# A change to a kernel

A Trainium2 kernel in raw Bass for eight cores. Each change is traced through the code before it is run; then its result is given, and at the end why.

## The inputs

From the reference program:

~~~python
kernel_name = 'mk_seq_postln_d1_jaxref_1024_f4214c'
def setup_inputs(seed: int = 0):
    np.random.seed(seed)
    _w = jnp.asarray
    def _L0_attn_setup():
        import jax, jax.numpy as jnp
        import numpy as np
        INV_SQRT2 = 0.7071067811865476
        def _haar_wavedec(x, level):
            details = []
            a = x
            for _ in range(level):
                e, o = (a[:, :, 0::2, :], a[:, :, 1::2, :])
                details.append((e - o) * INV_SQRT2)
                a = (e + o) * INV_SQRT2
            return [a] + details[::-1]
        def _haar_idwt_step(a, d):
            e = (a + d) * INV_SQRT2
            o = (a - d) * INV_SQRT2
            B, H, Lh, Dh = a.shape
            return jnp.stack([e, o], axis=3).reshape(B, H, 2 * Lh, Dh)
        key = jax.random.key(seed)
        ks = jax.random.split(key, 6)
        B, L, D, H, M = (8, 4096, 1024, 16, 3)
        Dh = D // H
        return {'query': jax.random.normal(ks[0], (B, L, D), jnp.float32), 'W_qkv': jax.random.normal(ks[1], (3 * D, D), jnp.float32) * 0.02, 'b_qkv': jnp.zeros((3 * D,), jnp.float32), 'W_out': jax.random.normal(ks[2], (D, D), jnp.float32) * 0.02, 'b_out': jnp.zeros((D,), jnp.float32), 'weight_q': jax.random.normal(ks[3], (H, M, Dh), jnp.float32), 'weight_v': jax.random.normal(ks[4], (H, M, Dh), jnp.float32)}
    _L0_attn_in = _L0_attn_setup()
    def _L0_ffn_setup():
        import jax, jax.numpy as jnp
        import numpy as np
        DIM = 1024
        HIDDEN = 3072
        SCALE = 1.0 / 127.0
        def _dequant(w_int, dtype):
            return w_int.astype(dtype) * jnp.asarray(SCALE, dtype)
        key = jax.random.key(seed)
        k_x, k_g, k_u, k_d = jax.random.split(key, 4)
        x = jax.random.normal(k_x, (4, 2048, DIM), dtype=jnp.float32)
        w_gate = jax.random.randint(k_g, (HIDDEN, DIM), -127, 128, dtype=jnp.int32)
        w_up = jax.random.randint(k_u, (HIDDEN, DIM), -127, 128, dtype=jnp.int32)
        w_down = jax.random.randint(k_d, (DIM, HIDDEN), -127, 128, dtype=jnp.int32)
        return {'x': x, 'w_gate': w_gate, 'w_up': w_up, 'w_down': w_down}
    _L0_ffn_in = _L0_ffn_setup()
    _d = {
        "L0_attn_query": _L0_attn_in["query"],
        "L0_attn_W_qkv": _L0_attn_in["W_qkv"],
        "L0_attn_b_qkv": _L0_attn_in["b_qkv"],
        "L0_attn_W_out": _L0_attn_in["W_out"],
        "L0_attn_b_out": _L0_attn_in["b_out"],
        "L0_attn_weight_q": _L0_attn_in["weight_q"],
        "L0_attn_weight_v": _L0_attn_in["weight_v"],
        "L0_ffn_w_gate": _L0_ffn_in["w_gate"],
        "L0_ffn_w_up": _L0_ffn_in["w_up"],
        "L0_ffn_w_down": _L0_ffn_in["w_down"],
    }
    _x0 = _d["L0_attn_query"]
    _d["L0_attn_query"] = jax.random.normal(jax.random.fold_in(jax.random.key(seed), 1), (2, 8192, 1024), dtype=_x0.dtype)
    del _x0
    return _d
~~~

## The kernel

This version passes the check below. Parts that the changes do not touch are left out, as marked.

~~~python
import numpy as np
import concourse.bass as bass
import concourse.mybir as mybir
from concourse.bass_utils import run_bass_kernel_spmd
F32 = mybir.dt.float32
BF16 = mybir.dt.bfloat16
I32 = mybir.dt.int32
I8 = mybir.dt.int8
U8 = mybir.dt.uint8
AF = mybir.ActivationFunctionType
ALU = mybir.AluOpType
NCORES = 8
D = 1024
TOK = 2048
NCH = 8
NG = 4
TG = 512
HCN = 24
NQ = 12
S_DEQ = 1.0 / 127.0
S_DEQ2 = S_DEQ * S_DEQ
EPS = 1e-5
NT = 16
NY = 3
NINV = 6
NB = 32
# ... lines 27 to 29 left out
BLOCKS = ([(0, 0), (1, 0), (0, 1), (1, 1)] + [(c, u) for c in range(2, NCH) for u in (0, 1)]
          + [(c, u) for c in range(NCH) for u in (2, 3)])
def _tiles(ap_):
    return ap_.rearrange("p (t i) -> p t i", i=128)
def _wout_bank(t, n):
    return (4 if t <= 6 else (4, 0, 2)[t % 3]) + n
def _down_bank(t, n):
    return (4, 2, 0)[(t % 8) % 3] + n
GU_ORDER = ("M5g", "N2g", "M5u", "N2u", "M1g", "M3g", "Q4g", "M1u", "M7g", "N6g", "M3u", "Q4u", "M7u", "N6u")
GU_A = {"g": 6, "u": 2}
GU_B = {"g": 7, "u": 3}
GU_C = {"g": 4, "u": 0}
GU_D = {"g": 5, "u": 1}
HO = tuple(range(0, 11)) + tuple(range(12, 23)) + (11, 23)
def _gu_done(j, name):
    return 14 * j + GU_ORDER.index(name) + 1
def _build_nc():
    nc = bass.Bass("TRN2", target_bir_lowering=False)
    xn_d = nc.dram_tensor("xn", [TOK, D], F32, kind="ExternalInput").ap()
    wq_d = nc.dram_tensor("wq", [NCH, 128, 8 * 128], F32, kind="ExternalInput").ap()
    wv_d = nc.dram_tensor("wv", [NCH, 128, 8 * 128], F32, kind="ExternalInput").ap()
    wo_d = nc.dram_tensor("wo", [NCH, 128, D], F32, kind="ExternalInput").ap()
    wgu_d = nc.dram_tensor("wgu", [NQ, 128, 8 * 512], I8, kind="ExternalInput").ap()
    wd_d = nc.dram_tensor("wd", [128, HCN * D], I8, kind="ExternalInput").ap()
    wfeat_d = nc.dram_tensor("wfeat", [128, NCH * 6], F32, kind="ExternalInput").ap()
    biasp_d = nc.dram_tensor("biasp", [128, NCH * 2], F32, kind="ExternalInput").ap()
    bout_d = nc.dram_tensor("bout", [1, D], F32, kind="ExternalInput").ap()
    y_d = nc.dram_tensor("y", [TOK, D], F32, kind="ExternalOutput").ap()
    AB = 212800
    _resv = nc.alloc_sbuf_tensor("resv", [128, AB], U8)
    BASE = nc.lookup_mloc(_resv).addr
    def at32(name, off, n):
        return nc.alloc_sbuf_tensor_at(name, [128, n], F32, offset=BASE + off).ap()
    def at16(name, off, n):
        return nc.alloc_sbuf_tensor_at(name, [128, n], BF16, offset=BASE + off).ap()
    cons = at32("t_cons", 0, 16)
    bias = at32("t_bias", 64, 16)
# ... lines 67 to 78 left out
    wd = at16("t_wd", o_h + 49152, HCN * D)
# ... lines 80 to 84 left out
    x1n = at16("t_x1n", o_x1n, NT * D)
    xh = at16("t_xh", o_x1n, 2 * NCH * 1024).rearrange("p (s k t) -> p s k t", k=NCH, t=1024)
    o_w = o_x1n + 32768
    wslot = [at16("t_w0", o_w, 7168), at16("t_w1", o_w + 14336, 7168)]
    slab = at16("t_slab", o_w, 16 * 1024)
    o_t = o_w + 28672
    tx = [at16(f"t_tx{i}", o_t + 4096 * i, 2048).rearrange("p (k t) -> p k t", t=TG) for i in range(3)]
    qb = at16("t_q", o_t + 4096, 4 * TG)
    pr = at16("t_p", o_t + 8192, 2 * 1024)
    o_s = o_t + 12288
    sg = [at32(f"t_sg{i}", o_s + 2048 * i, TG) for i in range(4)]
    a2 = at16("t_a2", o_s, 256).rearrange("p (t i) -> p t i", i=32)
    a1 = at16("t_a1", o_s + 512, 512).rearrange("p (t i) -> p t i", i=64)
    wo = at16("t_wo", o_s + 4096, NCH * D)
    yb = at32("t_yb", o_s + 8192, NY * D)
    haar = at16("t_haar", o_s + 20480, 128)
    assert o_s + 20480 + 256 <= AB
    def xblk(kb, gi):
        return x1T[:, 4 * kb:4 * kb + 4, TG * gi:TG * (gi + 1)]
    x_form = {"M5": xblk(1, 1), "N2": xblk(0, 0), "M1": tx[0], "M3": tx[1], "Q4": tx[2],
              "M7": xblk(1, 0), "N6": xblk(0, 1)}
    w_at = {"M5": 0, "M3": 1, "Q4": 2, "N6": 3, "M7": 4, "N2": 5, "M1": 6}
    def part(j, i):
        o = D * ((1, 2, 0), (0, 1, 2))[j // NQ][i // 2] + TG * (i % 2)
        return yb[:, o:o + TG]
    def w_form(j, m, u):
        o = 1024 * w_at[m] + 512 * u
        return wslot[j % 2][:, o:o + 512]
    pb = [nc.alloc_psum_tensor(f"pb{i}", [128, 512], F32).ap() for i in range(8)]
    S = nc.alloc_semaphore
# ... lines 115 to 127 left out
    s_mix = S("mix_step")
# ... lines 129 to 131 left out
    s_y1 = S("y1")
    s_bn = S("bn_part")
# ... lines 134 to 142 left out
    s_gu = S("gate_up")
    s_p5 = S("m5_copy")
    s_cp = S("corner_copy")
    s_w = S("w_pre")
    s_z = S("z_copy")
    s_fin = S("gate_up_final")
    s_silu = S("silu")
    s_h = S("hidden")
    s_wd = S("wdload")
    s_dn = S("down")
    s_y2 = S("y2")
    s_yn = S("y_norm")
    s_yst = [S(f"ystore{i}") for i in range(NY)]
    def ybt(t):
        return yb[:, D * (t % NY):D * (t % NY + 1)]
    def xrt(t):
        return xr[:, D * t:D * (t + 1)]
    def xbft(t):
        return xbf[:, D * (t % 4):D * (t % 4 + 1)]
    def slabt(c, si):
        return slab[:, 1024 * (2 * c + si):1024 * (2 * c + si + 1)]
    def q_buf(b):
        return _tiles(qb[:, TG * (b % 4):TG * (b % 4 + 1)])
    def p_buf(c):
        return _tiles(pr[:, 1024 * (c % 2):1024 * (c % 2 + 1)])
    def sync_prog(e):
        def x_load(t):
            e.dma_start(out=xrt(t), in_=xn_d[128 * t:128 * (t + 1), :]).then_inc(s_x[t], 16)
# ... lines 171 to 199 left out
    def pool_prog(e):
        e.memset(cons[:, 0:1], EPS).then_inc(s_memset, 1)
        e.memset(cons[:, 2:3], -0.5).then_inc(s_half, 1)
        def slab_load(c):
            e.dma_start(out=slabt(c, 0), in_=wq_d[c]).then_inc(s_slab[2 * c], 16)
            e.dma_start(out=slabt(c, 1), in_=wv_d[c]).then_inc(s_slab[2 * c + 1], 16)
        def haar_diag(n, cols, pattern, off, sign):
            e.wait_ge(s_haar, n)
            e.affine_select(out=cols, in_=cols, pattern=pattern, compare_op=ALU.not_equal, fill=sign,
                            base=-off, channel_multiplier=1).then_inc(s_haar, 1)
        def wo_load(kk):
            e.dma_start(out=wo[:, D * kk:D * (kk + 1)], in_=wo_d[kk]).then_inc(s_wo[kk], 16)
        def bias_add(t):
            e.wait_ge(s_x[t], 16)
            e.wait_ge(s_cast, t + 1)
            e.dma_start(out=xrt(t), in_=bout_d.to_broadcast([128, D]),
                        accum_op=ALU.add).then_inc(s_xb[t], 16)
        def wgu_load(j):
            w = wslot[j % 2]
            if j < 2:
                e.wait_ge(s_proj, (48, 60)[j])
            else:
                e.wait_ge(s_gu, _gu_done(j - 2, "Q4u"))
            e.dma_start(out=w[:, 0:3072], in_=wgu_d[j % NQ][:, 0:3072]).then_inc(s_wgu[j % 2], 16)
            if j >= 2:
                e.wait_ge(s_gu, _gu_done(j - 2, "N6u"))
            e.dma_start(out=w[:, 3072:4096], in_=wgu_d[j % NQ][:, 3072:4096]).then_inc(s_wgu[j % 2], 16)
        def rstd_pool(L):
            e.wait_ge(s_ag, L + 1)
            e.tensor_scalar(out=rs[:, L % 2:L % 2 + 1], in0=mv[:, 2 * (L % 2) + 1:2 * (L % 2) + 2], scalar1=EPS,
                            scalar2=None, op0=ALU.add).then_inc(s_rs, 1)
            e.wait_ge(s_rs, 2 * L + 1)
            e.tensor_tensor(out=rs[:, L % 2:L % 2 + 1], in0=rs[:, L % 2:L % 2 + 1], in1=cons[:, 2:3],
                            op=ALU.pow).then_inc(s_rs, 1)
        slab_load(0)
        e.memset(haar, 0.0).then_inc(s_haar, 1)
        for k in range(2):
            haar_diag(1 + k, haar[:, 64:128], [[-1, 64]], 64 * k, 1.0 - 2.0 * k)
# ... lines 238 to 255 left out
        rstd_pool(11)
        def wd_load(q):
            e.wait_ge(s_wout, 2 * NT)
            if q < 2:
                e.wait_ge(s_x1, NT)
            e.dma_start(out=wd[:, 6 * D * q:6 * D * (q + 1)],
                        in_=wd_d[:, 6 * D * q:6 * D * (q + 1)]).then_inc(s_wd, 16)
        for j in range(2, 2 * NQ):
            wgu_load(j)
            if j in (4, 6, 8, 10):
                rstd_pool(10 + j // 2)
            if j in (2, 3):
                wd_load(j)
            elif j in (11, 12):
                wd_load(j - 11)
    def tensor_prog(e):
        def haar_mm(t):
            e.wait_ge(s_cast, t + 1)
            for i in range(2):
                k = 2 * t + i
                if k >= 4:
                    e.wait_ge(s_hev, k - 3)
                for kk in range(4):
                    f = 128 * (4 * i + kk)
                    mm = e.matmul(pb[4 + k % 4][:, 128 * kk:128 * (kk + 1)], xbft(t)[:, f:f + 128], haar,
                                  start=True, stop=True, skip_group_check=True)
                mm.then_inc(s_hm, 1)
        def proj(b):
            c, u = BLOCKS[b]
# ... lines 285 to 297 left out
        def wout_mm(t, n, ks):
            for kk in ks:
                mm = e.matmul(pb[_wout_bank(t, n)], mix[:, kk * TOK + 128 * t:kk * TOK + 128 * (t + 1)],
                              wo[:, D * kk + TG * n:D * kk + TG * (n + 1)],
                              start=(kk == 0), stop=(kk == 7), skip_group_check=True)
            return mm
# ... lines 304 to 347 left out
        def product(j, name):
            m, u = name[0:2], name[2]
            if m == "M5":
                bank, opens = GU_A[u], True
            elif m == "N2":
                bank, opens = GU_B[u], True
            elif m == "M3":
                bank, opens = GU_A[u], False
            elif m == "Q4":
                bank, opens = GU_B[u], False
            elif m == "N6":
                bank, opens = GU_D[u], False
            else:
                bank, opens = GU_C[u], False
            w = w_form(j, m, 0 if u == "g" else 1)
            x = x_form[m]
            for kk in range(4):
                mm = e.matmul(pb[bank], w[:, 128 * kk:128 * (kk + 1)], x[:, kk, :],
                              start=(opens and kk == 0), stop=(kk == 3), skip_group_check=True)
            mm.then_inc(s_gu, 1)
        def quad(j):
            hh, q = j // NQ, j % NQ
            if q == 0:
                e.wait_ge(s_x1D, 128 * (hh + 1))
                if hh == 1:
                    e.wait_ge(s_y2, 15)
            else:
                e.wait_ge(s_silu, 4 * j)
            e.wait_ge(s_wf, 3 * j + 2)
            product(j, "M5g")
            product(j, "N2g")
            if q == 0:
                if hh == 0:
                    e.wait_ge(s_y1, 30)
                else:
                    e.wait_ge(s_y2, 15)
            else:
                e.wait_ge(s_cp, 4 * j)
            product(j, "M5u")
            if q == 0 and hh == 1:
                e.wait_ge(s_y2, 16)
            product(j, "N2u")
            e.wait_ge(s_w, 2 * j + 1)
            e.wait_ge(s_wf, 3 * j + 3)
            if q == 0:
                e.wait_ge(s_xt, 5 * hh + 2)
            product(j, "M1g")
            product(j, "M3g")
            if q == 0:
                e.wait_ge(s_xt, 5 * hh + 3)
            product(j, "Q4g")
            e.wait_ge(s_w, 2 * j + 2)
            product(j, "M1u")
            if q == 0:
                e.wait_ge(s_xt, 5 * hh + 4)
            e.wait_ge(s_z, 2 * j + 1)
            product(j, "M7g")
            if q == 0:
                e.wait_ge(s_xt, 5 * hh + 5)
            product(j, "N6g")
            product(j, "M3u")
            product(j, "Q4u")
            e.wait_ge(s_z, 2 * j + 2)
            product(j, "M7u")
            product(j, "N6u")
        for hh in range(2):
            for q in range(NQ):
                quad(NQ * hh + q)
            if hh == 0:
                e.wait_ge(s_wd, 64)
            for tt in range(8):
                t = 8 * hh + tt
                for n in range(2):
                    if tt >= 3:
                        e.wait_ge(s_y2, 2 * (t - 3) + n + 1)
                    elif tt == 0 and n == 0:
                        e.wait_ge(s_silu, 4 * NQ * (hh + 1))
                    for i, hc in enumerate(HO):
                        if tt == 0 and n == 0:
                            if i == 0:
                                e.wait_ge(s_h, 4 * NQ * (hh + 1) - 4)
                            if i == HCN - 2:
                                e.wait_ge(s_h, 4 * NQ * (hh + 1))
                        mm = e.matmul(pb[_down_bank(t, n)],
                                      h[:, hc * 1024 + 128 * tt:hc * 1024 + 128 * (tt + 1)],
                                      wd[:, D * hc + TG * n:D * hc + TG * (n + 1)],
                                      start=(i == 0), stop=(i == HCN - 1))
                    mm.then_inc(s_dn, 1)
    def scalar_prog(e):
        def haar_evict(t):
            for i in range(2):
                k = 2 * t + i
                e.wait_ge(s_hm, k + 1)
                e.activation(out=xh[:, t // 8, 4 * i:4 * i + 4, 128 * (t % 8):128 * (t % 8 + 1)],
                             in_=_tiles(pb[4 + k % 4]), func=AF.Copy, bias=0.0, scale=1.0).then_inc(s_hev, 1)
        def q_evict(b):
            c = BLOCKS[b][0]
# ... lines 445 to 449 left out
            e.activation(out=dst[:, :, 0:16], in_=src[:, :, 0:16], func=AF.Identity,
                         bias=bq8[:, c:c + 1], scale=al3[:, c, 0:1]).then_inc(s_q, 1)
            e.activation(out=dst[:, :, 16:32], in_=src[:, :, 16:32], func=AF.Copy,
                         bias=0.0, scale=al3[:, c, 1:2]).then_inc(s_q, 1)
# ... lines 454 to 457 left out
        def rstd(L):
            e.wait_ge(s_ag, L + 1)
            e.activation(out=rs[:, L % 2:L % 2 + 1], in_=mv[:, 2 * (L % 2) + 1:2 * (L % 2) + 2], func=AF.Ln,
                         bias=cons[:, 0:1], scale=1.0).then_inc(s_rs, 1)
            e.wait_ge(s_rs, 2 * L + 1)
            e.activation(out=rs[:, L % 2:L % 2 + 1], in_=rs[:, L % 2:L % 2 + 1], func=AF.Exp,
                         bias=0.0, scale=-0.5).then_inc(s_rs, 1)
# ... lines 465 to 486 left out
        def m5_copy(j, i):
            e.wait_ge(s_gu, _gu_done(j, "M5" + "gu"[i]))
            if j == 0:
                e.wait_ge(s_wout, 2 * NT)
            elif j == NQ:
                e.wait_ge(s_yst[0], 32)
            else:
                e.wait_ge(s_w, 2 * j - 1 + i)
            e.activation(out=part(j, i), in_=pb[GU_A["gu"[i]]], func=AF.Copy, bias=0.0, scale=1.0).then_inc(s_p5, 1)
        def corner_copy(j, i):
            u = "gu"[i // 2]
            e.wait_ge(s_gu, _gu_done(j, ("M3", "Q4")[i % 2] + u))
            if j == 0:
                e.wait_ge(s_wout, 2 * NT)
            elif j == NQ:
                e.wait_ge(s_yst[1 + i // 2], 48)
            else:
                e.wait_ge(s_fin, 4 * j - 3 + (1, 0, 3, 2)[i])
                if i >= 2:
                    e.wait_ge(s_h, 4 * j - 5 + i)
            e.activation(out=part(j, 2 + i), in_=pb[(GU_A, GU_B)[i % 2][u]], func=AF.Copy,
                         bias=0.0, scale=1.0).then_inc(s_cp, 1)
        def z_copy(j, i):
            u = "gu"[i]
            e.wait_ge(s_gu, _gu_done(j, "M1" + u))
            if i == 1 and j > 0:
                e.wait_ge(s_h, 4 * j)
            if j == 0:
                e.wait_ge(s_y1, 32 - 4 * i)
            elif j == NQ:
                e.wait_ge(s_y2, 16)
            e.activation(out=pb[GU_D[u]], in_=pb[GU_C[u]], func=AF.Copy, bias=0.0, scale=-1.0).then_inc(s_z, 1)
        def silu(j, i, bank):
            if j > 0:
                e.wait_ge(s_h, 4 * (j - 1) + i + 1)
            e.activation(out=sg[i], in_=pb[bank], func=AF.Silu, bias=0.0, scale=S_DEQ).then_inc(s_silu, 1)
        for hh in range(2):
            for q in range(NQ):
                j = NQ * hh + q
                m5_copy(j, 0)
# ... lines 527 to 538 left out
                e.wait_ge(s_fin, 4 * j + 2)
                silu(j, 3, GU_D["g"])
                corner_copy(j, 3)
            for tt in range(8):
                if NT + 8 * hh + tt != NT + 7:
                    rstd(NT + 8 * hh + tt)
    def vector_prog(e):
        def cast(t):
            e.wait_ge(s_x[t], 16)
            if t >= 4:
                e.wait_ge(s_hm, 2 * (t - 3))
            e.tensor_copy(xbft(t), xrt(t)).then_inc(s_cast, 1)
        def alphas():
            e.wait_ge(s_wfeat, 16)
            for j, cst in ((0, C_L3), (1, C_L3), (2, C_L2)):
                e.scalar_tensor_tensor(out=al3[:, :, j], in0=wf3[:, :, j], scalar=cst,
                                       in1=wf3[:, :, 3 + j], op0=ALU.mult, op1=ALU.mult).then_inc(s_alpha, 1)
            e.wait_ge(s_bias, 16)
            e.tensor_scalar(out=bv8, in0=bias3[:, :, 1], scalar1=8.0, scalar2=None,
                            op0=ALU.mult).then_inc(s_alpha, 1)
            e.wait_ge(s_alpha, 4)
            e.scalar_tensor_tensor(out=bq8, in0=bias3[:, :, 0], scalar=8.0, in1=al3[:, :, 0],
                                   op0=ALU.mult, op1=ALU.mult).then_inc(s_alpha, 1)
        def qv_product(b):
            c, u = BLOCKS[b]
# ... lines 564 to 574 left out
        def inverse(c, half):
            p = p_buf(c)
            n = NINV * (8 * half + c)
            e.wait_ge(s_pv, 2 * (BLOCKS.index((c, 2 * half + 1)) + 1))
            e.tensor_tensor(out=a2[:, :, 0:16], in0=p[:, :, 0:16], in1=p[:, :, 16:32],
                            op=ALU.add).then_inc(s_mix, 1)
            e.tensor_tensor(out=a2[:, :, 16:32], in0=p[:, :, 0:16], in1=p[:, :, 16:32],
                            op=ALU.subtract).then_inc(s_mix, 1)
            e.wait_ge(s_mix, n + 2)
            e.tensor_tensor(out=a1[:, :, 0:32], in0=a2, in1=p[:, :, 32:64], op=ALU.add).then_inc(s_mix, 1)
            e.tensor_tensor(out=a1[:, :, 32:64], in0=a2, in1=p[:, :, 32:64], op=ALU.subtract).then_inc(s_mix, 1)
            m = _tiles(mix[:, c * TOK + 1024 * half:c * TOK + 1024 * (half + 1)])
            e.wait_ge(s_mix, n + 4)
            e.tensor_tensor(out=m[:, :, 0:64], in0=a1, in1=p[:, :, 64:128], op=ALU.add).then_inc(s_mix, 1)
            e.tensor_tensor(out=m[:, :, 64:128], in0=a1, in1=p[:, :, 64:128], op=ALU.subtract).then_inc(s_mix, 1)
        def yt(L):
            return xrt(L) if L < NT else ybt(L)
        def bn_half(L, n, done):
            st = bst[:, 12 * (L % 2):12 * (L % 2 + 1)]
            e.wait_ge(done, 2 * (L % NT) + n + 1)
            e.bn_stats(out=st[:, 6 * n:6 * (n + 1)], in_=yt(L)[:, TG * n:TG * (n + 1)]).then_inc(s_bn, 1)
        def bn_join(L):
            e.wait_ge(s_bn, 2 * L + 2)
            e.bn_aggr(out=mv[:, 2 * (L % 2):2 * (L % 2 + 1)], in_=bst[:, 12 * (L % 2):12 * (L % 2 + 1)]).then_inc(s_ag, 1)
        def stats(L, done):
            for n in range(2):
                bn_half(L, n, done)
            bn_join(L)
        def normalise(L, dst, lo, hi, done):
            if lo == 0:
                e.wait_ge(s_rs, 2 * L + 2)
            e.tensor_scalar(out=dst, in0=yt(L)[:, lo:hi], scalar1=mv[:, 2 * (L % 2):2 * (L % 2) + 1],
                            scalar2=rs[:, L % 2:L % 2 + 1], op0=ALU.subtract, op1=ALU.mult).then_inc(done, 1)
        def x1_norm(t):
            normalise(t, x1n[:, D * t:D * (t + 1)], 0, D, s_x1)
        def y_norm(t):
            normalise(NT + t, ybt(NT + t), 0, D, s_yn)
        def w_sum(j, i):
            w = wslot[j % 2].rearrange("p (s f) -> p s f", f=1024)
            if i == 0:
                e.wait_ge(s_wgu[j % 2], 32 * (j // 2 + 1))
                if j >= 2:
                    e.wait_ge(s_gu, _gu_done(j - 2, "N6u"))
                e.tensor_tensor(out=w[:, 4:6], in0=w[:, 0:4:3], in1=w[:, 2:3].to_broadcast([128, 2, 1024]),
                                op=ALU.add).then_inc(s_wf, 1)
            elif i == 1:
                e.wait_ge(s_wf, 3 * j + 1)
                e.tensor_tensor(out=w[:, 0:4:3], in0=w[:, 0:4:3], in1=w[:, 1:2].to_broadcast([128, 2, 1024]),
                                op=ALU.add).then_inc(s_wf, 1)
            else:
                e.tensor_tensor(out=w[:, 6], in0=w[:, 1], in1=w[:, 2], op=ALU.subtract).then_inc(s_wf, 1)
        def x_sum(hh, i):
            e.wait_ge(s_x1D, 128 * (hh + 1))
            if i >= 3:
                e.wait_ge(s_xt, 5 * hh + i)
            out, a, b = ((tx[0], xblk(0, 0), xblk(1, 1)), (tx[1], xblk(0, 1), xblk(1, 1)),
                         (tx[2], xblk(1, 0), xblk(0, 0)), (xblk(1, 0), xblk(1, 0), xblk(1, 1)),
                         (xblk(0, 1), xblk(0, 0), xblk(0, 1)))[i]
            e.tensor_tensor(out=out, in0=a, in1=b, op=ALU.subtract if i in (1, 2) else ALU.add).then_inc(s_xt, 1)
        def w_pre(j, i):
            u = "gu"[i]
            e.wait_ge(s_gu, _gu_done(j, "N2" + u))
            e.wait_ge(s_p5, 2 * j + 1 + i)
            if i == 0 and j > 0:
                e.wait_ge(s_silu, 4 * j)
            elif i == 1 and j > 0:
                e.wait_ge(s_h, 4 * j - 1)
            if j == 0:
                e.wait_ge(s_y1, 2 * NT)
            e.tensor_tensor(out=pb[GU_C[u]], in0=pb[GU_B[u]], in1=part(j, i), op=ALU.subtract).then_inc(s_w, 1)
        def final(j, i):
            u = "gu"[i // 2]
            e.wait_ge(s_gu, _gu_done(j, ("M7", "N6")[i % 2] + u))
            e.wait_ge(s_cp, 4 * j + 2 * (i // 2) + 2)
            bank = pb[(GU_C, GU_D)[i % 2][u]]
            e.tensor_tensor(out=bank, in0=bank, in1=part(j, 2 + 2 * (i // 2) + 1 - i % 2),
                            op=ALU.subtract).then_inc(s_fin, 1)
        def h_mult(j, i):
            hc = j % NQ + (0, NQ, 0, NQ)[i]
            gi = (1, 0, 0, 1)[i]
            e.wait_ge(s_silu, 4 * j + i + 1)
            if i < 2:
                e.wait_ge(s_cp, 4 * j + 3 + i)
                up = part(j, 4 + i)
            else:
                e.wait_ge(s_fin, 4 * j + i + 1)
                up = pb[(GU_C, GU_D)[i - 2]["u"]]
            e.tensor_tensor(out=h[:, hc * 1024 + gi * TG:hc * 1024 + (gi + 1) * TG],
                            in0=up, in1=sg[i], op=ALU.mult).then_inc(s_h, 1)
        def y1_add(t):
            e.wait_ge(s_xb[t], 16)
            for n in range(2):
                e.wait_ge(s_wout, 2 * t + n + 1)
                e.tensor_tensor(out=xrt(t)[:, TG * n:TG * (n + 1)], in0=pb[_wout_bank(t, n)],
                                in1=xrt(t)[:, TG * n:TG * (n + 1)], op=ALU.add).then_inc(s_y1, 1)
# ... lines 670 to 714 left out
        for hh in range(2):
            for q in range(NQ):
# ... lines 717 to 723 left out
                if q < NQ - 1:
                    for i in range(3):
                        w_sum(j + 1, i)
                if 1 <= j < 10 and j % 2:
                    x1_norm(11 + j // 2)
                elif 1 <= j < 10:
                    stats(11 + j // 2, s_y1)
                final(j, 0)
                final(j, 1)
                if q == 0 and hh == 1:
                    e.wait_ge(s_dn, 16)
                h_mult(j, 0)
                h_mult(j, 1)
                final(j, 2)
                final(j, 3)
                h_mult(j, 2)
            h_mult(NQ * hh + NQ - 1, 3)
            for tt in range(8):
                t = 8 * hh + tt
                if t >= NY:
                    e.wait_ge(s_yst[(NT + t) % NY], 16 * (t // NY))
                for n in range(2):
                    e.wait_ge(s_dn, 2 * t + n + 1)
                    e.scalar_tensor_tensor(out=ybt(NT + t)[:, TG * n:TG * (n + 1)], in0=pb[_down_bank(t, n)],
                                           scalar=S_DEQ2, in1=x1n[:, D * t + TG * n:D * t + TG * (n + 1)],
                                           op0=ALU.mult, op1=ALU.add).then_inc(s_y2, 1)
                    bn_half(NT + t, n, s_y2)
                bn_join(NT + t)
                if t == 7:
                    continue
                if t < NT - 1:
                    y_norm(t)
                else:
                    normalise(NT + t, ybt(NT + t)[:, 0:TG], 0, TG, s_yn)
                    normalise(NT + t, ybt(NT + t)[:, TG:D], TG, D, s_yn)
                if 1 <= t < 4:
                    w_sum(NQ, t - 1)
                if t == 4:
                    x_sum(1, 0)
                elif t in (5, 6):
                    x_sum(1, 2 * t - 9)
                    x_sum(1, 2 * t - 8)
    with nc.Block() as block:
        block.sync(sync_prog)
        block.scalar(scalar_prog)
# ... lines 769 to 772 left out
def _pack_lhsT(w_t, n_out_chunks):
    d_in, d_out = w_t.shape
    k = d_in // 128
    a = w_t.reshape(k, 128, n_out_chunks, 128)
    return np.ascontiguousarray(a.transpose(2, 1, 0, 3)).reshape(n_out_chunks, 128, k * 128)
# ... lines 778 to 789 left out
    wo = np.ascontiguousarray(w_out.T).reshape(NCH, 128, D)
    def _to_i8(a):
        assert a.dtype == np.int32 and a.dtype.byteorder in ("=", "<")
        return np.ascontiguousarray(a.view(np.int8)[..., 0::4])
# ... lines 794 to 799 left out
    wd = _to_i8(np.ascontiguousarray(
        w_down.T.reshape(HCN, 128, D).transpose(1, 0, 2)).reshape(128, HCN * D))
    def _per_partition(a):
        return np.ascontiguousarray(a.reshape(NCH, 128, -1).transpose(1, 0, 2)).reshape(128, -1)
# ... lines 804 to 809 left out
def kernel(**inputs):
    x = np.asarray(inputs["L0_attn_query"], dtype=np.float32)
    common = _host_pack(inputs)
    _BREV = [0, 4, 2, 6, 1, 5, 3, 7]
# ... lines 814 to 821 left out
~~~

## The check

Each version is built for the chip and then run in the instruction-level simulator with its race detector on. The run must end, and the outputs must be finite and agree with the reference within bounds. A version can fail by a data race, a semaphore race, a deadlock, NaN or inf, wrong values, a read of memory that it has not written, or a refusal by the build. The simulator fills memory that was never written with NaN and refuses most reads of bytes that still belong to an earlier tile.

## Change 1, to the kernel above

~~~diff
--- before.py
+++ after.py
@@ -33,14 +33,13 @@
     return ap_.rearrange("p (t i) -> p t i", i=128)
 def _wout_bank(t, n):
     return (4 if t <= 6 else (4, 0, 2)[t % 3]) + n
-def _down_bank(t, n):
-    return (4, 2, 0)[(t % 8) % 3] + n
 GU_ORDER = ("M5g", "N2g", "M5u", "N2u", "M1g", "M3g", "Q4g", "M1u", "M7g", "N6g", "M3u", "Q4u", "M7u", "N6u")
 GU_A = {"g": 6, "u": 2}
 GU_B = {"g": 7, "u": 3}
 GU_C = {"g": 4, "u": 0}
 GU_D = {"g": 5, "u": 1}
-HO = tuple(range(0, 11)) + tuple(range(12, 23)) + (11, 23)
+NK = HCN // 2
+DN_BANKS = ((6, 7, 4, 5), (2, 3, 0, 1))
 def _gu_done(j, name):
     return 14 * j + GU_ORDER.index(name) + 1
 def _build_nc():
@@ -87,22 +86,42 @@
     o_w = o_x1n + 32768
     wslot = [at16("t_w0", o_w, 7168), at16("t_w1", o_w + 14336, 7168)]
     slab = at16("t_slab", o_w, 16 * 1024)
-    o_t = o_w + 28672
+    tf = at16("t_tf", o_w, 3 * NK * TG).rearrange("p (s c f) -> p s c f", c=NK, f=TG)
+    o_s = o_w + 28672
+    sg = [at32(f"t_sg{i}", o_s + 2048 * i, TG) for i in range(4)]
+    wo = at16("t_wo", o_s + 4096, NCH * D)
+    yb = at32("t_yb", o_s + 8192, NY * D)
+    o_t = o_s + 20480
     tx = [at16(f"t_tx{i}", o_t + 4096 * i, 2048).rearrange("p (k t) -> p k t", t=TG) for i in range(3)]
+    hs = at16("t_hs", o_t, 4 * NK * 128).rearrange("p (s c t) -> p s c t", c=NK, t=128)
+    a2 = at16("t_a2", o_t, 256).rearrange("p (t i) -> p t i", i=32)
+    a1 = at16("t_a1", o_t + 512, 512).rearrange("p (t i) -> p t i", i=64)
     qb = at16("t_q", o_t + 4096, 4 * TG)
     pr = at16("t_p", o_t + 8192, 2 * 1024)
-    o_s = o_t + 12288
-    sg = [at32(f"t_sg{i}", o_s + 2048 * i, TG) for i in range(4)]
-    a2 = at16("t_a2", o_s, 256).rearrange("p (t i) -> p t i", i=32)
-    a1 = at16("t_a1", o_s + 512, 512).rearrange("p (t i) -> p t i", i=64)
-    wo = at16("t_wo", o_s + 4096, NCH * D)
-    yb = at32("t_yb", o_s + 8192, NY * D)
-    haar = at16("t_haar", o_s + 20480, 128)
-    assert o_s + 20480 + 256 <= AB
+    haar = at16("t_haar", o_t + 12288, 128)
+    assert o_t + 12288 + 256 <= AB
+    h3 = h.rearrange("p (c t) -> p c t", t=1024)
+    wd3 = wd.rearrange("p (c d) -> p c d", d=D)
+    def h_block(pair, r, k):
+        o = 256 * (pair % 4) + 128 * r
+        return h3[:, NK * k:NK * (k + 1), o:o + 128]
+    def h_slot(pair, name):
+        order = {"s1": 0, "s7": 1, "s6": 2, "free": 3}
+        for _ in range(pair % 4):
+            order = {"s7": order["free"], "s6": order["s1"], "s1": order["s7"], "free": order["s6"]}
+        return hs[:, order[name]]
+    def w_block(k, n):
+        return wd3[:, NK * k:NK * (k + 1), TG * n:TG * (n + 1)]
     def xblk(kb, gi):
         return x1T[:, 4 * kb:4 * kb + 4, TG * gi:TG * (gi + 1)]
-    x_form = {"M5": xblk(1, 1), "N2": xblk(0, 0), "M1": tx[0], "M3": tx[1], "Q4": tx[2],
-              "M7": xblk(1, 0), "N6": xblk(0, 1)}
+    def x_temp(hh, i):
+        if hh == 0:
+            return tx[i]
+        return x1n[:, 2048 * i:2048 * (i + 1)].rearrange("p (k t) -> p k t", t=TG)
+    def x_form(hh, m):
+        if m in ("M1", "M3", "Q4"):
+            return x_temp(hh, ("M1", "M3", "Q4").index(m))
+        return {"M5": xblk(1, 1), "N2": xblk(0, 0), "M7": xblk(1, 0), "N6": xblk(0, 1)}[m]
     w_at = {"M5": 0, "M3": 1, "Q4": 2, "N6": 3, "M7": 4, "N2": 5, "M1": 6}
     def part(j, i):
         o = D * ((1, 2, 0), (0, 1, 2))[j // NQ][i // 2] + TG * (i % 2)
@@ -149,7 +168,15 @@
     s_silu = S("silu")
     s_h = S("hidden")
     s_wd = S("wdload")
+    s_wp = S("wd_in_place")
+    s_tf = S("wd_sum")
+    s_hp = S("h_sum")
     s_dn = S("down")
+    s_p3 = S("m3_copy")
+    s_dw = S("down_pre")
+    s_pc = S("down_corner_copy")
+    s_zd = S("down_z_copy")
+    s_df = S("down_final")
     s_y2 = S("y2")
     s_yn = S("y_norm")
     s_yst = [S(f"ystore{i}") for i in range(NY)]
@@ -218,6 +245,8 @@
             w = wslot[j % 2]
             if j < 2:
                 e.wait_ge(s_proj, (48, 60)[j])
+            elif j in (NQ, NQ + 1):
+                e.wait_ge(s_dn, 7 * 3 + (4, 6)[j - NQ])
             else:
                 e.wait_ge(s_gu, _gu_done(j - 2, "Q4u"))
             e.dma_start(out=w[:, 0:3072], in_=wgu_d[j % NQ][:, 0:3072]).then_inc(s_wgu[j % 2], 16)
@@ -262,12 +291,12 @@
                         in_=wd_d[:, 6 * D * q:6 * D * (q + 1)]).then_inc(s_wd, 16)
         for j in range(2, 2 * NQ):
             wgu_load(j)
-            if j in (4, 6, 8, 10):
-                rstd_pool(10 + j // 2)
+            if j in (3, 4, 5, 6):
+                rstd_pool(9 + j)
             if j in (2, 3):
                 wd_load(j)
-            elif j in (11, 12):
-                wd_load(j - 11)
+            elif j in (7, 8):
+                wd_load(j - 7)
     def tensor_prog(e):
         def haar_mm(t):
             e.wait_ge(s_cast, t + 1)
@@ -360,17 +389,64 @@
             else:
                 bank, opens = GU_C[u], False
             w = w_form(j, m, 0 if u == "g" else 1)
-            x = x_form[m]
+            x = x_form(j // NQ, m)
             for kk in range(4):
                 mm = e.matmul(pb[bank], w[:, 128 * kk:128 * (kk + 1)], x[:, kk, :],
                               start=(opens and kk == 0), stop=(kk == 3), skip_group_check=True)
             mm.then_inc(s_gu, 1)
+        def down_product(bank, left, right, opens):
+            for c in range(NK):
+                yield c
+                mm = e.matmul(pb[bank], left[:, c], right[:, c], start=(opens and c == 0), stop=(c == NK - 1),
+                              skip_group_check=True)
+            mm.then_inc(s_dn, 1)
+        def down_pair(pair):
+            hh, first, second = pair // 4, pair % 4 == 0, pair % 4 == 1
+            a, b, cc, d = DN_BANKS[pair % 2]
+            done = 4 * NQ * (hh + 1)
+            if first:
+                e.wait_ge(s_silu, done)
+                e.wait_ge(s_wp, 6)
+                e.wait_ge(s_h, done - 4)
+            elif second:
+                e.wait_ge(s_cp, done)
+                e.wait_ge(s_h, done)
+            else:
+                e.wait_ge(s_y2, 4 * (pair - 2) + 1)
+                e.wait_ge(s_pc, 2 * (pair - 2) + 1)
+            for c in down_product(a, h_block(pair, 0, 0), w_block(0, 1), True):
+                if first and c == NK - 1:
+                    e.wait_ge(s_h, done - 1)
+            if not first and not second:
+                e.wait_ge(s_y2, 4 * (pair - 2) + 2)
+                e.wait_ge(s_pc, 2 * (pair - 2) + 2)
+            for c in down_product(b, h_block(pair, 1, 1), w_block(1, 0), True):
+                pass
+            e.wait_ge(s_hp, 5 * pair + 2)
+            e.wait_ge(s_p3, pair + 1)
+            for c in down_product(a, h_block(pair, 0, 1), w_block(1, 1), False):
+                pass
+            e.wait_ge(s_hp, 5 * pair + 5)
+            e.wait_ge(s_dw, pair + 1)
+            e.wait_ge(s_tf, 9 * hh + 3)
+            for c in down_product(cc, h_slot(pair, "s1"), tf[:, 0], False):
+                pass
+            for c in down_product(b, h_block(pair, 1, 0), w_block(0, 0), False):
+                pass
+            e.wait_ge(s_zd, pair + 1)
+            for c in down_product(cc, h_slot(pair, "s7"), tf[:, 1], False):
+                if first and c % 4 == 0:
+                    e.wait_ge(s_tf, 9 * hh + 4 + c // 4)
+            for c in down_product(d, h_slot(pair, "s6"), tf[:, 2], False):
+                if first and c % 4 == 0:
+                    e.wait_ge(s_tf, 9 * hh + 7 + c // 4)
         def quad(j):
             hh, q = j // NQ, j % NQ
             if q == 0:
                 e.wait_ge(s_x1D, 128 * (hh + 1))
                 if hh == 1:
-                    e.wait_ge(s_y2, 15)
+                    e.wait_ge(s_y2, 12)
+                    e.wait_ge(s_pc, 6)
             else:
                 e.wait_ge(s_silu, 4 * j)
             e.wait_ge(s_wf, 3 * j + 2)
@@ -380,12 +456,14 @@
                 if hh == 0:
                     e.wait_ge(s_y1, 30)
                 else:
-                    e.wait_ge(s_y2, 15)
+                    e.wait_ge(s_y2, 13)
+                    e.wait_ge(s_pc, 7)
             else:
                 e.wait_ge(s_cp, 4 * j)
             product(j, "M5u")
             if q == 0 and hh == 1:
-                e.wait_ge(s_y2, 16)
+                e.wait_ge(s_y2, 14)
+                e.wait_ge(s_pc, 8)
             product(j, "N2u")
             e.wait_ge(s_w, 2 * j + 1)
             e.wait_ge(s_wf, 3 * j + 3)
@@ -413,26 +491,8 @@
         for hh in range(2):
             for q in range(NQ):
                 quad(NQ * hh + q)
-            if hh == 0:
-                e.wait_ge(s_wd, 64)
-            for tt in range(8):
-                t = 8 * hh + tt
-                for n in range(2):
-                    if tt >= 3:
-                        e.wait_ge(s_y2, 2 * (t - 3) + n + 1)
-                    elif tt == 0 and n == 0:
-                        e.wait_ge(s_silu, 4 * NQ * (hh + 1))
-                    for i, hc in enumerate(HO):
-                        if tt == 0 and n == 0:
-                            if i == 0:
-                                e.wait_ge(s_h, 4 * NQ * (hh + 1) - 4)
-                            if i == HCN - 2:
-                                e.wait_ge(s_h, 4 * NQ * (hh + 1))
-                        mm = e.matmul(pb[_down_bank(t, n)],
-                                      h[:, hc * 1024 + 128 * tt:hc * 1024 + 128 * (tt + 1)],
-                                      wd[:, D * hc + TG * n:D * hc + TG * (n + 1)],
-                                      start=(i == 0), stop=(i == HCN - 1))
-                    mm.then_inc(s_dn, 1)
+            for pair in range(4 * hh, 4 * hh + 4):
+                down_pair(pair)
     def scalar_prog(e):
         def haar_evict(t):
             for i in range(2):
@@ -514,12 +574,40 @@
             if j == 0:
                 e.wait_ge(s_y1, 32 - 4 * i)
             elif j == NQ:
-                e.wait_ge(s_y2, 16)
+                e.wait_ge(s_y2, 12 + 4 * i)
             e.activation(out=pb[GU_D[u]], in_=pb[GU_C[u]], func=AF.Copy, bias=0.0, scale=-1.0).then_inc(s_z, 1)
         def silu(j, i, bank):
             if j > 0:
                 e.wait_ge(s_h, 4 * (j - 1) + i + 1)
+            if j == NQ:
+                e.wait_ge(s_dn, 7 * 4)
             e.activation(out=sg[i], in_=pb[bank], func=AF.Silu, bias=0.0, scale=S_DEQ).then_inc(s_silu, 1)
+        def m3_copy(pair):
+            t = 2 * pair
+            e.wait_ge(s_dn, 7 * pair + 1)
+            if pair % 4 == 0:
+                e.wait_ge(s_h, 4 * NQ * (pair // 4 + 1))
+            if t >= NY:
+                e.wait_ge(s_yst[(NT + t) % NY], 16 * (t // NY))
+            e.activation(out=ybt(NT + t)[:, 0:TG], in_=pb[DN_BANKS[pair % 2][0]], func=AF.Copy,
+                         bias=0.0, scale=1.0).then_inc(s_p3, 1)
+        def down_corner(pair, i):
+            t = 2 * pair + i
+            e.wait_ge(s_dn, 7 * pair + (3, 5)[i])
+            if i == 0:
+                e.wait_ge(s_dw, pair + 1)
+            elif t >= NY:
+                e.wait_ge(s_yst[(NT + t) % NY], 16 * (t // NY))
+            e.activation(out=ybt(NT + t)[:, TG * i:TG * (i + 1)], in_=pb[DN_BANKS[pair % 2][i]], func=AF.Copy,
+                         bias=0.0, scale=1.0).then_inc(s_pc, 1)
+        def down_z(pair):
+            cc, d = DN_BANKS[pair % 2][2:4]
+            e.wait_ge(s_dn, 7 * pair + 4)
+            if pair % 4 == 1:
+                e.wait_ge(s_h, 4 * NQ * (pair // 4 + 1))
+            elif pair % 4 >= 2:
+                e.wait_ge(s_y2, 4 * (pair - 2) + 4)
+            e.activation(out=pb[d], in_=pb[cc], func=AF.Copy, bias=0.0, scale=1.0).then_inc(s_zd, 1)
         for hh in range(2):
             for q in range(NQ):
                 j = NQ * hh + q
@@ -539,9 +627,14 @@
                 e.wait_ge(s_fin, 4 * j + 2)
                 silu(j, 3, GU_D["g"])
                 corner_copy(j, 3)
-            for tt in range(8):
-                if NT + 8 * hh + tt != NT + 7:
-                    rstd(NT + 8 * hh + tt)
+            for pair in range(4 * hh, 4 * hh + 4):
+                m3_copy(pair)
+                down_corner(pair, 0)
+                down_z(pair)
+                down_corner(pair, 1)
+                rstd(NT + 2 * pair)
+                if pair != 3:
+                    rstd(NT + 2 * pair + 1)
     def vector_prog(e):
         def cast(t):
             e.wait_ge(s_x[t], 16)
@@ -589,16 +682,16 @@
             e.tensor_tensor(out=m[:, :, 64:128], in0=a1, in1=p[:, :, 64:128], op=ALU.subtract).then_inc(s_mix, 1)
         def yt(L):
             return xrt(L) if L < NT else ybt(L)
-        def bn_half(L, n, done):
+        def bn_half(L, n, done, count):
             st = bst[:, 12 * (L % 2):12 * (L % 2 + 1)]
-            e.wait_ge(done, 2 * (L % NT) + n + 1)
+            e.wait_ge(done, count)
             e.bn_stats(out=st[:, 6 * n:6 * (n + 1)], in_=yt(L)[:, TG * n:TG * (n + 1)]).then_inc(s_bn, 1)
         def bn_join(L):
-            e.wait_ge(s_bn, 2 * L + 2)
+            e.wait_ge(s_bn, 2 * L + (3 if L >= NT and L % 2 == 0 else 2))
             e.bn_aggr(out=mv[:, 2 * (L % 2):2 * (L % 2 + 1)], in_=bst[:, 12 * (L % 2):12 * (L % 2 + 1)]).then_inc(s_ag, 1)
         def stats(L, done):
             for n in range(2):
-                bn_half(L, n, done)
+                bn_half(L, n, done, 2 * L + n + 1)
             bn_join(L)
         def normalise(L, dst, lo, hi, done):
             if lo == 0:
@@ -613,6 +706,8 @@
             w = wslot[j % 2].rearrange("p (s f) -> p s f", f=1024)
             if i == 0:
                 e.wait_ge(s_wgu[j % 2], 32 * (j // 2 + 1))
+                if j in (NQ, NQ + 1):
+                    e.wait_ge(s_dn, 7 * 3 + (4, 7)[j - NQ])
                 if j >= 2:
                     e.wait_ge(s_gu, _gu_done(j - 2, "N6u"))
                 e.tensor_tensor(out=w[:, 4:6], in0=w[:, 0:4:3], in1=w[:, 2:3].to_broadcast([128, 2, 1024]),
@@ -622,13 +717,84 @@
                 e.tensor_tensor(out=w[:, 0:4:3], in0=w[:, 0:4:3], in1=w[:, 1:2].to_broadcast([128, 2, 1024]),
                                 op=ALU.add).then_inc(s_wf, 1)
             else:
+                if j == NQ:
+                    e.wait_ge(s_dn, 7 * 3 + 6)
                 e.tensor_tensor(out=w[:, 6], in0=w[:, 1], in1=w[:, 2], op=ALU.subtract).then_inc(s_wf, 1)
+        def wd_in_place(i):
+            c = slice(4 * (i % 3), 4 * (i % 3) + 4)
+            e.wait_ge(s_wd, 64)
+            out, b = ((w_block(0, 1), w_block(1, 1)), (w_block(1, 0), w_block(0, 0)))[i // 3]
+            e.tensor_tensor(out=out[:, c], in0=out[:, c], in1=b[:, c], op=ALU.subtract).then_inc(s_wp, 1)
+        def wd_sum(hh, s, i):
+            c = slice(4 * i, 4 * i + 4)
+            if s == 0:
+                e.wait_ge(s_wd, 64)
+                e.wait_ge(s_gu, _gu_done(NQ * (hh + 1) - 2, "N6u"))
+                a, b = w_block(0, 0), w_block(1, 1)
+            else:
+                e.wait_ge(s_gu, _gu_done(NQ * (hh + 1) - 1, "N6u"))
+                e.wait_ge(s_h, 4 * NQ * (hh + 1))
+                e.wait_ge(s_wp, 6)
+                e.wait_ge(s_tf, 9 * hh + i + 1)
+                a, b = (w_block(1, 0), w_block(0, 1))[s - 1], tf[:, 0]
+            e.tensor_tensor(out=tf[:, s, c], in0=a[:, c], in1=b[:, c], op=ALU.add).then_inc(s_tf, 1)
+        def h_sum(pair, i):
+            hh = pair // 4
+            n = 5 * pair
+            if pair % 4 == 0:
+                e.wait_ge(s_gu, _gu_done(NQ * (hh + 1) - 1, "N6u"))
+                e.wait_ge(s_h, 4 * NQ * (hh + 1) - 1)
+                if pair > 0:
+                    e.wait_ge(s_dn, 7 * pair)
+            else:
+                e.wait_ge(s_h, 4 * NQ * (hh + 1))
+                e.wait_ge(s_dn, 7 * (pair - 1) + (0, 0, 4, 4, 6)[i])
+            if i in (1, 3):
+                e.wait_ge(s_hp, n + i)
+            blocks = {(r, k): h_block(pair, r, k) for r in range(2) for k in range(2)}
+            out, a, b = ((h_slot(pair, "s7"), blocks[0, 1], blocks[1, 1]), (blocks[0, 1], blocks[0, 1], blocks[0, 0]),
+                         (h_slot(pair, "s6"), blocks[1, 0], blocks[0, 0]), (blocks[1, 0], blocks[1, 0], blocks[1, 1]),
+                         (h_slot(pair, "s1"), blocks[0, 0], blocks[1, 1]))[i]
+            e.tensor_tensor(out=out, in0=a, in1=b, op=ALU.subtract if i in (0, 2) else ALU.add).then_inc(s_hp, 1)
+        def down_pre(pair):
+            a, b, cc, d = DN_BANKS[pair % 2]
+            e.wait_ge(s_dn, 7 * pair + 2)
+            e.wait_ge(s_p3, pair + 1)
+            if pair % 4 == 0:
+                e.wait_ge(s_silu, 4 * NQ * (pair // 4 + 1))
+            elif pair % 4 == 1:
+                e.wait_ge(s_z, 2 * NQ * (pair // 4 + 1))
+            else:
+                e.wait_ge(s_zd, pair - 1)
+            e.tensor_tensor(out=pb[cc], in0=pb[b], in1=ybt(NT + 2 * pair)[:, 0:TG], op=ALU.add).then_inc(s_dw, 1)
+        def down_final(pair, i):
+            bank = pb[DN_BANKS[pair % 2][2 + i]]
+            e.wait_ge(s_dn, 7 * pair + 6 + i)
+            e.wait_ge(s_pc, 2 * pair + 1 + i)
+            e.tensor_tensor(out=bank, in0=bank, in1=ybt(NT + 2 * pair + i)[:, TG * i:TG * (i + 1)],
+                            op=ALU.subtract).then_inc(s_df, 1)
+        def down_out(pair, i):
+            t, n = ((2 * pair, 1), (2 * pair + 1, 0), (2 * pair, 0), (2 * pair + 1, 1))[i]
+            if i < 2:
+                e.wait_ge(s_dn, 7 * pair + (3, 5)[i])
+                if t >= NY:
+                    e.wait_ge(s_yst[(NT + t) % NY], 16 * (t // NY))
+            else:
+                e.wait_ge(s_df, 2 * pair + i - 1)
+            e.scalar_tensor_tensor(out=ybt(NT + t)[:, TG * n:TG * (n + 1)], in0=pb[DN_BANKS[pair % 2][i]],
+                                   scalar=S_DEQ2, in1=x1n[:, D * t + TG * n:D * t + TG * (n + 1)],
+                                   op0=ALU.mult, op1=ALU.add).then_inc(s_y2, 1)
+            bn_half(NT + t, n, s_y2, 4 * pair + i + 1)
         def x_sum(hh, i):
             e.wait_ge(s_x1D, 128 * (hh + 1))
+            if hh == 0 and i == 0:
+                e.wait_ge(s_mix, NINV * 16)
+            if hh == 1 and i < 3:
+                e.wait_ge(s_y2, 12)
             if i >= 3:
                 e.wait_ge(s_xt, 5 * hh + i)
-            out, a, b = ((tx[0], xblk(0, 0), xblk(1, 1)), (tx[1], xblk(0, 1), xblk(1, 1)),
-                         (tx[2], xblk(1, 0), xblk(0, 0)), (xblk(1, 0), xblk(1, 0), xblk(1, 1)),
+            out, a, b = ((x_temp(hh, 0), xblk(0, 0), xblk(1, 1)), (x_temp(hh, 1), xblk(0, 1), xblk(1, 1)),
+                         (x_temp(hh, 2), xblk(1, 0), xblk(0, 0)), (xblk(1, 0), xblk(1, 0), xblk(1, 1)),
                          (xblk(0, 1), xblk(0, 0), xblk(0, 1)))[i]
             e.tensor_tensor(out=out, in0=a, in1=b, op=ALU.subtract if i in (1, 2) else ALU.add).then_inc(s_xt, 1)
         def w_pre(j, i):
@@ -641,6 +807,8 @@
                 e.wait_ge(s_h, 4 * j - 1)
             if j == 0:
                 e.wait_ge(s_y1, 2 * NT)
+            elif j == NQ:
+                e.wait_ge(s_zd, 3 + i)
             e.tensor_tensor(out=pb[GU_C[u]], in0=pb[GU_B[u]], in1=part(j, i), op=ALU.subtract).then_inc(s_w, 1)
         def final(j, i):
             u = "gu"[i // 2]
@@ -724,45 +892,81 @@
                 if q < NQ - 1:
                     for i in range(3):
                         w_sum(j + 1, i)
-                if 1 <= j < 10 and j % 2:
-                    x1_norm(11 + j // 2)
-                elif 1 <= j < 10:
-                    stats(11 + j // 2, s_y1)
+                else:
+                    for i in range(3):
+                        wd_sum(hh, 0, i)
+                if 1 <= j <= 5:
+                    x1_norm(10 + j)
+                    if j < 5:
+                        stats(11 + j, s_y1)
+                elif j in (7, 8):
+                    for i in range(2):
+                        wd_in_place(2 * (j - 7) + i)
+                elif j in (9, 10):
+                    wd_in_place(j - 5)
                 final(j, 0)
                 final(j, 1)
                 if q == 0 and hh == 1:
-                    e.wait_ge(s_dn, 16)
+                    e.wait_ge(s_dn, 7 * 4)
                 h_mult(j, 0)
                 h_mult(j, 1)
                 final(j, 2)
-                final(j, 3)
-                h_mult(j, 2)
-            h_mult(NQ * hh + NQ - 1, 3)
-            for tt in range(8):
-                t = 8 * hh + tt
-                if t >= NY:
-                    e.wait_ge(s_yst[(NT + t) % NY], 16 * (t // NY))
-                for n in range(2):
-                    e.wait_ge(s_dn, 2 * t + n + 1)
-                    e.scalar_tensor_tensor(out=ybt(NT + t)[:, TG * n:TG * (n + 1)], in0=pb[_down_bank(t, n)],
-                                           scalar=S_DEQ2, in1=x1n[:, D * t + TG * n:D * t + TG * (n + 1)],
-                                           op0=ALU.mult, op1=ALU.add).then_inc(s_y2, 1)
-                    bn_half(NT + t, n, s_y2)
-                bn_join(NT + t)
-                if t == 7:
-                    continue
-                if t < NT - 1:
-                    y_norm(t)
+                if q < NQ - 1:
+                    final(j, 3)
+                    h_mult(j, 2)
+            pair = 4 * hh
+            h_mult(j, 2)
+            h_sum(pair, 0)
+            h_sum(pair, 1)
+            final(j, 3)
+            h_mult(j, 3)
+            for i in range(2, 5):
+                h_sum(pair, i)
+            for pair in range(4 * hh, 4 * hh + 4):
+                more = pair % 4 < 3
+                down_pre(pair)
+                if pair % 4 == 0:
+                    for i in range(3):
+                        wd_sum(hh, 1, i)
+                elif more:
+                    h_sum(pair + 1, 0)
+                    h_sum(pair + 1, 1)
+                elif hh == 0:
+                    x_sum(1, 0)
+                    x_sum(1, 1)
+                down_out(pair, 0)
+                if pair % 4 == 0:
+                    for i in range(3):
+                        wd_sum(hh, 2, i)
+                    h_sum(pair + 1, 0)
+                    h_sum(pair + 1, 1)
+                if more:
+                    h_sum(pair + 1, 2)
+                    h_sum(pair + 1, 3)
+                elif hh == 0:
+                    for i in range(2, 5):
+                        x_sum(1, i)
+                down_out(pair, 1)
+                down_final(pair, 0)
+                down_out(pair, 2)
+                bn_join(NT + 2 * pair)
+                if more:
+                    h_sum(pair + 1, 4)
+                elif hh == 0:
+                    w_sum(NQ, 0)
+                    w_sum(NQ, 1)
+                y_norm(2 * pair)
+                down_final(pair, 1)
+                down_out(pair, 3)
+                bn_join(NT + 2 * pair + 1)
+                if pair == 3:
+                    w_sum(NQ, 2)
+                elif pair < 7:
+                    y_norm(2 * pair + 1)
                 else:
+                    t = 2 * pair + 1
                     normalise(NT + t, ybt(NT + t)[:, 0:TG], 0, TG, s_yn)
                     normalise(NT + t, ybt(NT + t)[:, TG:D], TG, D, s_yn)
-                if 1 <= t < 4:
-                    w_sum(NQ, t - 1)
-                if t == 4:
-                    x_sum(1, 0)
-                elif t in (5, 6):
-                    x_sum(1, 2 * t - 9)
-                    x_sum(1, 2 * t - 8)
     with nc.Block() as block:
         block.sync(sync_prog)
         block.scalar(scalar_prog)
~~~

### Trace

1. Hunks in order.
- Constants: `_down_bank` and `HO` go; `NK` = 12 and `DN_BANKS` = (6,7,4,5), (2,3,0,1) arrive.
- Layout: `sg`, `wo`, `yb` move to `o_s = o_w + 28672`, `tx`, `a2`, `a1`, `qb`, `pr`, `haar` follow; `tf` overlays `wslot` and `sg`, `hs` overlays `tx`. `x_form` becomes a function; half 1 takes its temporaries from `x1n`.
- Eight new semaphores.
- Pool: waits for j = 12, 13; earlier `rstd_pool` and `wd_load`.
- PE: `down_product`, `down_pair`, new first-quad waits; the old down loop goes, with its `s_wd`, `s_y2`, `s_silu`, `s_h` waits.
- ACT: `m3_copy`, `down_corner`, `down_z`; `z_copy` and `silu` waits.
- DVE: bn counts, `wd_in_place`, `wd_sum`, `h_sum`, `down_pre`, `down_final`, `down_out`, new order.

2. Layout in bytes. The old end was o_w+28672+12288+20480+256; the new one is o_w+28672+20480+12288+256, the same. `tf` is 3·12·512·2 = 36864 = 28672 + 8192, exactly both slots plus `sg`. `hs` is 4·12·128·2 = 12288, exactly `tx`. `slab` (32768) now reaches `sg[0:2]` and ends where `wo` starts. `sg` is first written by a silu that follows gate products, which PE issues after all projections. `a2`/`a1` share `tx[0]`; `x_sum(0,0)` waits `s_mix` ≥ 96 = 6·16. No overlap is left open.

3. Is the algebra right? Weights become W01−W11 and W10−W00 in place; tf0 = W00+W11; tf1 = W10−W00+tf0 = W10+W11; tf2 = W01−W11+tf0 = W01+W00. With `h`: s7 = H01−H11, H01 += H00, s6 = H10−H00, H10 += H11, s1 = H00+H11.
Bank a = M3, then M3+M5 = Y01. Bank b = M4, then M4+M2 = Y10. `down_pre` puts M3+M4 in cc; s1·tf0 makes M1+M3+M4; `down_z` copies that to d. cc + M7 − (M3+M5) = Y00; d + M6 − (M2+M4) = Y11. `down_out` pairs (t,n) as (2p,1), (2p+1,0), (2p,0), (2p+1,1), matching a, b, cc, d. The weight integers stay within ±254, exact in bf16. In-place weights are made once (indices 0..5 at j = 7,7,8,8,9,10) and half 1 reuses them.

4. Accumulation onto DVE or ACT data in cc and d without `start`: the Trainium skill's PSUM page says a matmul without the flag adds only where the bit is set, and that those engines leave the bits alone. Banks 0, 1, 4, 5 were written whole by earlier matmuls, and no later `start=True` touches them (only A and B open, banks 6, 7, 2, 3). Each `start` clears only its own bank, so the bits stand.

5. `h` readiness. Pair 0 covers tokens 0–255, written by `h_mult` i = 1, 2 (gi = 0). `h_sum(0,0)` waits 47 = 4·11+3, the count after `h_mult(11,2)`. PE starts at 44 and waits 47 before chunk c = 11, which is hc 11. Later pairs wait 48. In-place H01 comes after s7 by `s_hp` n+1, H10 after s6 by n+3. PE takes H01 after 5p+2 and H10 and s1 after 5p+5.

6. `hs` rotation. Pair 0: s1=0, s7=1, s6=2, free=3. Pair 1: s7=3, s6=0, s1=1. Slot 0 is rewritten after dn 4 (s1 consumed), slot 1 after dn 6 (s7 consumed). Pair 4 waits dn 28. `tx` readers of half 0 end with gu_done(11,"N6u"), which pair 0 waits; half 1 leaves `tx` unused.

7. `tf` against the slots. `wd_sum(0,0)` waits gu_done(10,"N6u"), which frees slot 0; s = 1, 2 wait quad 11 and `s_h` 48, so `sg` has been read. On the way back: wgu 12 lands in bytes 0–8192 after dn 25 (tf0 consumed); wgu 13 in 14336–22528 after dn 27 (tf1); `w_sum(12,2)` writes 12288–14336 after dn 27; `w_sum(13,0)` writes 22528–26624 after dn 28; `silu(12)` waits dn 28. Every tail byte is covered.

8. Banks. Pair 0 opens 6, 7 after `s_silu` 48, whose last silu waits `s_fin` 46, itself after the g corner copies. Pair 1 opens 2, 3 after `s_cp` 48. Pair 2 waits y2 1, 2 and pc 1, 2; `down_pre(2)` waits zd 1; `down_z(2)` waits y2 4. Quad 12: bank 6 after y2 12, pc 6; bank 2 after y2 13, pc 7; bank 3 after y2 14, pc 8; bank 4 after zd 3, bank 0 after zd 4; bank 5 after y2 12, bank 1 after y2 16. All match.

9. Can ACT and DVE meet in one bank? `down_corner(p,0)` and `down_out(p,0)` both read bank a after dn 7p+3, and nothing orders them; bank b likewise after dn 7p+5. Both are reads, so no data value depends on the order. The PSUM page nevertheless counts reads against reads as collisions on silicon. Whether the check's detector counts a read pair is not settled by the printed lines, so this remains a risk. Write pairs are ordered: `down_final` waits `s_pc`, PE waits `s_p3`, `s_dw`, `s_zd`.

10. `yb` reuse. `m3_copy` at t = 4 uses slot 2 and waits 16 (t = 1 stored); t = 6, slot 1, 32; t = 8, slot 0, 32 (t = 2, 5); t = 10, slot 2, 48; `down_corner` at t = 9, slot 1, 48. For t = 0, 1, 2 the old parts of j = 11 were read before `s_h` 48. The M3 copy is overwritten by the corner only after `s_dw`; `down_out(p,2)` overwrites the corner after `s_df`.

11. Statistics counts. Per pair the bn order is (2p,1), (2p+1,0), (2p,0), (2p+1,1). The even join needs 2L+3 and the odd join 2L+2, as written. For LN1, `stats(12)` runs at j = 1 and `x1_norm(12)` at j = 2; pool's `rstd_pool(12)` follows `wgu_load(3)`, which waits only quad 1. Likewise 15 at j = 5 follows wgu 6, after quad 4.

12. Cycles? `wd_in_place` at j = 7 waits `s_wd` 64; pool issues the last load after wgu 8, which needs quad 6, and `s_x1` 16, reached at j = 5. `m3_copy(p+1)` sits behind `rstd(2p+1)`, which needs `down_out(p,3)`, hence dn 7p+7; no PE product of pair p waits on that copy. Pair 3 skips `y_norm(7)` and `rstd(23)`, as before; those calls fall in left-out lines. No cycle appears.

13. Half 1 temporaries take `x1n[:, 0:6144]`, tiles 0–5, whose last use is `down_out` up to y2 12, which `x_sum(1,i<3)` waits. The transposes feeding half 1 are in left-out `sync_prog` lines. `x_sum(1,3)` and `(1,4)` keep the `s_xt` chain.

14. Operand legality: each DVE operation has at most one PSUM input, the down matmuls are 128×128 by 128×512 into one bank, and Pool stays off PSUM.

15. Weighing: no certain fault was found. The riskiest accesses are the `tf` overlay, closed by `e.wait_ge(s_dn, 7 * 3 + (4, 6)[j - NQ])` and its companions, and the paired reads of step 9, harmless unless read pairs count as conflicts. The forecast is a pass.

Verdict before the run: it passes the check (chance of passing: 77 in 100).

### Result

The version failed with a data race.

~~~text
PsumBankConflict: PSUM bank conflict (core 0): Activation READ(pb6) and the earlier DVE READ(pb6) both use PSUM bank 6, partitions 0-31, and nothing orders them: the earlier instruction is DVE instruction #457 and engine Activation is only synchronized with DVE instructions through #453.
Prior Instruction I-6015 : DVE TensorScalarPtr out=[dt.float32@t_yb_69_set+1536:[[3072, 128], [1, 512]]] in=[dt.float32@pb6_set:[[512, 128], [1, 512]], 0.00006200012400024799, dt.bfloat16@t_x1n_58_set+512:[[16384, 128], [1, 512]]] op0=AluOpType.mult reverse0=False op1=AluOpType.add reverse1=False apply_transpose=False is_tensor_scalar_addr=False is_scalar_tensor_tensor=True is_tensor_tensor_scan=False negate_second_output=False  update:S[y2]++1
Current Instruction I-896 : ACT Activation out=[dt.float32@t_yb_69_set+1024:[[3072, 128], [1, 512]]] in=[dt.float32@pb6_set:[[512, 128], [1, 512]], 0, 1, 0] func=ActivationFunctionType.Copy  update:S[down_corner_copy]++1
~~~

## Trying a fix

Step 9 already found it: `down_corner(0, 0)` is the Activation READ(pb6) and `down_out(0, 0)` the DVE READ, #457. The corner's `s_dw` wait reaches only `down_pre(0)`, #453. Bank b has the same gap. `down_out` must wait for each corner copy through `s_pc`.

~~~diff
--- before.py
+++ after.py
@@ -778,4 +778,5 @@
             if i < 2:
                 e.wait_ge(s_dn, 7 * pair + (3, 5)[i])
+                e.wait_ge(s_pc, 2 * pair + 1 + i)
                 if t >= NY:
                     e.wait_ge(s_yst[(NT + t) % NY], 16 * (t // NY))
~~~

Counts 2p+1 and 2p+2 put both DVE reads behind the corner copies of banks a and b in all eight pairs. The copies need `down_pre(p)`, PE products 3 and 5 and stores of earlier pairs, all issued before the waiting `down_out`, so no cycle should form. No space changes. The remaining risk is a fault hidden behind this one, most likely at the overlays or in an interaction with left-out lines. Chance of passing: 86 in 100.

The patched version passed the check.

The pass confirms that ordering both reader pairs closes the reported fault and that no deadlock or hidden fault follows in the check; the patched version was not run on a chip. It cures the fault. It gives up the overlap of the paired reads, and it also puts `down_out(p, 1)` behind `down_z(p)`, which ACT issues before `down_corner(p, 1)`. "`down_out` must wait" is too strong: `down_corner` could instead wait for `s_y2` at 4p+1+i. The `s_dn` wait kept beside `s_pc` is now redundant.

## Why change 1 failed

The Trainium skill's PSUM page decides the case: two engines may not use one bank and quadrant at once, reads against reads included. Before the change only DVE's `scalar_tensor_tensor` read the down banks, so no second reader existed. On a chip the result would be at risk wherever the reads overlap: the page measured ScalarE-read with VectorE-read raising the error on every execute, with mostly wrong data in the readers.

The trace in hindsight. Step 9 reached the exact pair and both waits, then went wrong in weighing them: "Both are reads, so no data value depends on the order." That was assumed. Colliding readers can get wrong data, so values do depend on whether the reads overlap.

The same step cited the page's rule and left the detector's view open. The printed check does not name bank conflicts, but the page's rule was reason enough to count the pair as a fault. `(3, 5)[i]` in both `down_corner` and `down_out`, with no wait on `s_pc` in `down_out` for i < 2 and none on this pair's `s_y2` counts in `down_corner`, showed before the run that nothing orders the pair. Step 15 then called these reads "harmless unless read pairs count as conflicts", repeating the error.

Step 8's "All match" considers when banks are reopened and not this pair of readers. The counts rechecked in steps 5, 7 and 13 agree with the code, and the patched version passed with them unchanged.

To carry over. When a change gives a PSUM bank a second reader on another engine, check that one read is ordered after the other's completion wherever both touch the same quadrant. Two such readers released by the same matmul count, with nothing else ordering them, are a bank conflict, not a harmless read pair.
